# A change to a kernel

A Trainium2 kernel in Tile. Each change is traced through the code before it is run; then its result is given, and at the end why.

## The kernel

This version passes the check below. Parts that the changes do not touch are left out, as marked.

~~~python
import math
from contextlib import ExitStack
import concourse.bass as bass
import concourse.tile as tile
from concourse import mybir
from concourse.masks import make_identity
from concourse._compat import with_exitstack
F32 = mybir.dt.float32
F32R = mybir.dt.float32r
AF = mybir.ActivationFunctionType
ALU = mybir.AluOpType
AX = mybir.AxisListType
PSUM = bass.MemoryType.PSUM
DRAM = bass.MemoryType.DRAM
P = 128
EPS = 1e-5
MASKED_BIAS = -10000.0
MASK_FILL = -1e8
@with_exitstack
def decoder_layer(
    ctx: ExitStack,
    tc: tile.TileContext,
# ... lines 23 to 29 left out
    wq_t: bass.AP,
    bq: bass.AP,
    wk_t: bass.AP,
    bk: bass.AP,
# ... lines 34 to 46 left out
):
    nc = tc.nc
    T, L, E = x.shape
    KV = ctx_t.shape[2]
    M, INNER = w1.shape
    H = 16
    D = E // H
    NC = E // P
    HC = P // D
    NB = L // P
    NT = 4
    N = NT * P
    NU = L // N
    NJ = INNER // 2
# ... lines 61 to 68 stand in the diff
    def all_partitions(src, n, name, pool, dtype=F32):
        t = pool.tile([P, n], dtype, name=name)
        nc.gpsimd.dma_start(out=t, in_=src.partition_broadcast(P))
        return t
    def per_feature(src, name, pool):
        t = pool.tile([P, NC], F32, name=name)
        with nc.allow_non_contiguous_dma(reason="a bias, once"):
            nc.gpsimd.dma_start(out=t, in_=src.rearrange("(c p) -> p c", p=P))
        return t
    def column(src):
        return src.rearrange("(m o) -> m o", o=1)
    def split3(ps, lh, ll, rh, rl, n):
        for c in range(n):
            nc.tensor.matmul(ps, lh(c), rh(c), start=(c == 0), stop=False)
            nc.tensor.matmul(ps, lh(c), rl(c), start=False, stop=False)
            nc.tensor.matmul(ps, ll(c), rh(c), start=False, stop=(c == n - 1))
    ident = const.tile([P, P], F32, name="ident")
    make_identity(nc, ident)
    neg_half = const.tile([P, NT], F32, name="neg_half")
    nc.gpsimd.memset(neg_half, -0.5)
    x1 = [dram.tile([T, P, E], F32, name=f"x1_{b}") for b in range(NB)]
    wq_d = [dram.tile([P, NC, E], F32, name=f"wq_d{i}") for i in range(2)]
    wo_d = [dram.tile([P, NC, E], F32, name=f"wo_d{i}") for i in range(2)]
    win_d = [dram.tile([P, NC, 2 * M], F32, name=f"win_d{i}") for i in range(2)]
    wout_d = [dram.tile([P, E], F32, name=f"wout_d{i}") for i in range(2)]
    kt_d = [dram.tile([E, T * KV], F32, name=f"kt_d{i}") for i in range(2)]
    kx_d = dram.tile([4, T * KV], F32, name="kx_d")
    v_d = dram.tile([KV, T, E], F32, name="v_d")
    bias_d = [dram.tile([P, E], F32, name=f"bias_d{i}") for i in range(2)]
    def layernorm(xt, pool):
        stats = pool.tile([P, NT, 6], F32, name="stats")
        mv = pool.tile([P, NT, 2], F32, name="mv")
# ... lines 101 to 107 stand in the diff
        nc.vector.scalar_tensor_tensor(shift, mv[:, :, 0], -1.0, rstd, ALU.mult, ALU.mult)
        return rstd, shift
# ... lines 110 to 120 stand in the diff
        nc.vector.tensor_tensor(dl, ps, dh, ALU.subtract)
# ... lines 122 to 132 stand in the diff
            if scale == 1.0:
                nc.scalar.copy(dh, st)
                nc.gpsimd.tensor_tensor(dl, st, dh, ALU.subtract)
            else:
                nc.scalar.mul(dh, st, scale)
                nc.vector.scalar_tensor_tensor(dl, st, scale, dh, ALU.mult, ALU.subtract)
# ... lines 139 to 148 stand in the diff
        wol = wts.tile([P, NC, E], F32R, name="wol")
        for i in range(3):
            for c in range(NC):
                cols = slice(i * E, (i + 1) * E)
                split_weight(
                    qkv_wt[c * P : (c + 1) * P, cols], wh[:, c, cols], wl[:, c, cols], SCALE if i == 0 else 1.0
                )
        bqk = all_partitions(qkv_b[0 : 2 * E], 2 * E, "bqk", wts)
        nc.vector.tensor_scalar(bqk[:, 0:E], bqk[:, 0:E], SCALE, None, ALU.mult)
        def folded(bias_v, bias_o, w, name, pool, keep=None):
            bcol = per_feature(bias_v, name + "c", two)
            bc = one.tile([P, NC, P], F32, name="bc")
            nc.vector.tensor_copy(bc, bcol.unsqueeze(2).to_broadcast([P, NC, P]))
            ps = ps_mm.tile([P, E], F32, name="mm")
            for c in range(NC):
                nc.tensor.matmul(ps, bc[:, c, :], w(c), start=(c == 0), stop=(c == NC - 1))
            b = pool.tile([P, E], F32, name=name)
            nc.gpsimd.dma_start(out=b, in_=bias_o.partition_broadcast(P))
            nc.vector.tensor_tensor(b, ps, b, ALU.add)
            return b
        def split_square(src, dst):
            raw = one.tile([P, NC, E], F32, name="raw")
            nc.sync.dma_start(out=raw, in_=src.rearrange("(c p) f -> p c f", p=P))
            for c in range(NC):
                dst(c, raw[:, c, :])
            return lambda c: raw[:, c, :]
        def to_out(c, st):
            nc.scalar.copy(woh[:, c, :], st)
# ... lines 177 to 229 stand in the diff
            nc.vector.tensor_tensor(sc, sc, mx.unsqueeze(2).to_broadcast([P, T, T, H]), ALU.subtract)
            nc.scalar.activation(sc, sc, AF.Exp)
# ... lines 232 to 281 stand in the diff
                    h = stage.tile([P, E], F32R, name="sth")
                    lo = stage.tile([P, E], F32R, name="stl")
                    split_weight(wq_t[c * P : (c + 1) * P, :], h, lo, SCALE)
                    move(nc.sync, out=wq_d[0][:, c, :], in_=h)
                    move(nc.sync, out=wq_d[1][:, c, :], in_=lo)
            elif step == 1:
                def to_dram(c, st):
                    h = stage.tile([P, E], F32R, name="sth")
                    lo = stage.tile([P, E], F32R, name="stl")
                    nc.scalar.copy(h, st)
                    nc.gpsimd.tensor_tensor(lo, st, h, ALU.subtract)
                    move(nc.sync, out=wo_d[0][:, c, :], in_=h)
                    move(nc.sync, out=wo_d[1][:, c, :], in_=lo)
                w = split_square(wo_t, to_dram)
                b = folded(bv, bo, w, "b2_cross", two)
                nc.sync.dma_start(out=bias_d[0], in_=b)
            elif step == 2:
                st = stage.tile([P, NC, 2 * M], F32, name="st512")
                for i in range(2):
                    nc.sync.dma_start(
                        out=st[:, :, i * M : (i + 1) * M], in_=win.rearrange("(c p) m -> p c m", p=P)
# ... lines 303 to 305 left out
                nc.scalar.copy(h, st)
                nc.gpsimd.tensor_tensor(lo, st, h, ALU.subtract)
                move(nc.sync, out=win_d[0], in_=h)
                move(nc.sync, out=win_d[1], in_=lo)
                st = stage.tile([P, E], F32, name="st512")
                for i in range(2):
                    nc.sync.dma_start(out=st[i * M : (i + 1) * M, :], in_=wout)
                h = stage.tile([P, E], F32R, name="sth")
                lo = stage.tile([P, E], F32R, name="stl")
                nc.scalar.copy(h, st)
                nc.gpsimd.tensor_tensor(lo, st, h, ALU.subtract)
                move(nc.sync, out=wout_d[0], in_=h)
                move(nc.sync, out=wout_d[1], in_=lo)
                bcol = two.tile([P, 1], F32, name="b2c")
                nc.gpsimd.dma_start(out=bcol[0:M], in_=column(b2))
                bc = one.tile([P, NC, P], F32, name="bc")
                nc.vector.tensor_copy(bc[0:M, 0, :], bcol[0:M].to_broadcast([M, P]))
                ps = ps_mm.tile([P, E], F32, name="mm")
                nc.tensor.matmul(ps, bc[0:M, 0, :], st[0:M, :], start=True, stop=True)
                b = two.tile([P, E], F32, name="b2_cross")
                nc.gpsimd.dma_start(out=b, in_=bout.partition_broadcast(P))
                nc.vector.tensor_tensor(b, ps, b, ALU.add)
                nc.sync.dma_start(out=bias_d[1], in_=b)
            elif step == 3:
                ct = one.tile([P, NC, T * KV], F32, name="raw")
                nc.sync.dma_start(out=ct, in_=ctx_t.rearrange("(c p) t k -> p c (t k)", p=P))
                mask8 = all_partitions(mask, T * KV, "mask8", one, mybir.dt.uint8)
                valid = one.tile([P, T * KV], F32, name="valid")
                nc.vector.tensor_copy(valid, mask8)
                bk_sb = per_feature(bk, "bk_sb", one)
                fill = stage.tile([P, T * KV], F32, name="st512")
                nc.vector.tensor_scalar(fill, valid, -1.0, -MASK_FILL, ALU.add, ALU.mult)
                h = stage.tile([P, T * KV], F32R, name="sth")
                lo = stage.tile([P, T * KV], F32R, name="stl")
                nc.vector.tensor_copy(h, fill)
                nc.vector.tensor_tensor(lo, fill, h, ALU.subtract)
                move(nc.sync, out=kx_d[0:1, :], in_=h[0:1, :])
                move(nc.sync, out=kx_d[1:2, :], in_=lo[0:1, :])
                ones = stage.tile([P, T * KV], F32R, name="sth")
                nc.vector.tensor_scalar(ones, valid, 0.0, 1.0, ALU.mult, ALU.add)
                move(nc.sync, out=kx_d[2:4, :], in_=ones[0:2, :])
                for f in range(NC):
                    wk = stage.tile([P, NC, P], F32, name="st512")
                    nc.sync.dma_start(
                        out=wk, in_=wk_t[:, f * P : (f + 1) * P].rearrange("(c p) f -> p c f", p=P)
                    )
                    ps = ps_mm.tile([P, T * KV], F32, name="mm")
                    for c in range(NC):
                        nc.tensor.matmul(ps, wk[:, c, :], ct[:, c, :], start=(c == 0), stop=(c == NC - 1))
                    kf = stage.tile([P, T * KV], F32, name="st512")
                    nc.vector.scalar_tensor_tensor(kf, ps, bk_sb[:, f : f + 1], valid, ALU.add, ALU.mult)
                    h = stage.tile([P, T * KV], F32R, name="sth")
                    lo = stage.tile([P, T * KV], F32R, name="stl")
                    nc.vector.tensor_copy(h, kf)
                    nc.gpsimd.tensor_tensor(lo, kf, h, ALU.subtract)
                    move(nc.sync, out=kt_d[0][f * P : (f + 1) * P, :], in_=h)
                    move(nc.sync, out=kt_d[1][f * P : (f + 1) * P, :], in_=lo)
                for f in range(NC):
                    wv = stage.tile([P, NC, P], F32, name="st512")
                    nc.sync.dma_start(
                        out=wv, in_=wv_t[:, f * P : (f + 1) * P].rearrange("(c p) f -> p c f", p=P)
                    )
                    ps = ps_mm.tile([P, T, P], F32, name="mm")
                    for t in range(T):
                        for c in range(NC):
                            nc.tensor.matmul(
                                ps[:, t, :],
                                ct[:, c, t * KV : (t + 1) * KV],
                                wv[:, c, :],
                                start=(c == 0),
                                stop=(c == NC - 1),
                            )
# ... lines 378 to 393 stand in the diff
    def fetched(src, shape, name, dtype=F32R):
# ... lines 395 to 407 stand in the diff
    w1_sb = wts.tile([P, NJ], F32, name="w1_sb")
    b1_sb = wts.tile([P, NJ], F32, name="b1_sb")
    w2_sb = wts.tile([P, NJ], F32, name="w2_sb")
    with nc.allow_non_contiguous_dma(reason="small weights, once"):
        for i in range(2):
            rows = slice(i * M, (i + 1) * M)
            js = slice(i * NJ, (i + 1) * NJ)
            nc.gpsimd.dma_start(out=bin2[rows, :], in_=column(bin_))
# ... lines 416 to 619 stand in the diff
    from concourse.bass_utils import run_bass_kernel_spmd
    def as_is(name):
# ... lines 622 to 627 stand in the diff
        "mask": as_is("mask_BxS2_bf1").view(np.uint8).reshape(-1),
        "qkv_wt": flipped("L0_attn_qkv_w"),
# ... lines 630 to 639 stand in the diff
        "bo": as_is("L0_xattn_bo"),
        "win": as_is("L0_ffn_Win"),
        "bin_": as_is("L0_ffn_bin_"),
        "w1": as_is("L0_ffn_W1"),
        "b1": as_is("L0_ffn_b1"),
        "w2": as_is("L0_ffn_W2"),
        "b2": as_is("L0_ffn_b2"),
        "wout": as_is("L0_ffn_Wout"),
        "bout": as_is("L0_ffn_bout"),
    }
    nc = bacc.Bacc("TRN2", target_bir_lowering=False, num_devices=1)
    arrays, args = {}, []
    for name, a in given.items():
        arrays[f"in_{name}"] = a
        args.append(
            nc.dram_tensor(f"in_{name}", a.shape, mybir.dt.from_np(a.dtype), kind="ExternalInput").ap()
        )
    shape = given["x"].shape
    args.append(nc.dram_tensor("out_0", shape, F32, kind="ExternalOutput").ap())
    with tile.TileContext(nc) as tc:
        decoder_layer(tc, *args)
    r = run_bass_kernel_spmd(nc, [arrays], core_ids=[0])
    return r.results[0]["out_0"]
~~~

## The check

Each version is built for the chip and then run in the instruction-level simulator with its race detector on. The run must end, and the outputs must be finite and agree with the reference within bounds. A version can fail by a data race, a semaphore race, a deadlock, NaN or inf, wrong values, a read of memory that it has not written, or a refusal by the build. The simulator fills memory that was never written with NaN and refuses most reads of bytes that still belong to an earlier tile. Tile gives a tile its slot at its first write; tiles of one tag take their slots in the order in which the code first writes them, while other ready work may be reordered; a deadlock over slots is found when the kernel is built. The race detector takes semaphore waits and drains, with what follows from them, as order. Queue order serves between TensorE's matmuls and transposes, except in the row-tile case below; on another engine it does not order a compute instruction's write after an earlier compute instruction's read, whatever the distance. It also counts as data races, when nothing orders them, two engines on one PSUM bank and 32-partition quadrant, reads included; two matmuls from different row tiles of one tiling mode into one bank and quadrant; and two Pool instructions in which different Q7 cores both read or both write the same 16 partitions, the cores being counted from each operand's start partition. A wait on an engine's compute instruction covers its earlier compute instructions. Most reads of SBUF or PSUM bytes last written under another tensor's name are refused, padding included.

## Change 1, to the kernel above

~~~diff
--- before.py
+++ after.py
@@ -61,8 +61,6 @@
     SCALE = 1.0 / math.sqrt(D)
     const = ctx.enter_context(tc.tile_pool(name="const", bufs=1))
     dram = ctx.enter_context(tc.tile_pool(name="dram", bufs=1, space=DRAM))
-    ps_mm = ctx.enter_context(tc.tile_pool(name="ps_mm", bufs=3, space=PSUM))
-    ps_tr = ctx.enter_context(tc.tile_pool(name="ps_tr", bufs=1, space=PSUM))
     def move(eng, out, in_):
         out, in_ = (a.bitcast(F32) if a.dtype == F32R else a for a in (out, in_))
         eng.dma_start(out=out, in_=in_)
@@ -101,7 +99,7 @@
         rstd = pool.tile([P, NT], F32, name="rstd")
         shift = pool.tile([P, NT], F32, name="shift")
         for i in range(NT):
-            nc.vector.bn_stats(stats[:, i, :], xt[:, i, :])
+            nc.vector.bn_stats(stats[:, i, :], xt[i])
             nc.vector.bn_aggr(mv[:, i, :], stats[:, i, :])
         nc.vector.tensor_scalar(rstd, mv[:, :, 1], EPS, None, ALU.add)
         nc.gpsimd.tensor_tensor(rstd, rstd, neg_half, ALU.pow)
@@ -110,11 +108,11 @@
     def normalised(xt, i, rstd, shift, pool):
         xn = pool.tile([P, E], F32, name="xn")
         nc.scalar.activation(
-            xn, xt[:, i, :], AF.Identity, bias=shift[:, i : i + 1], scale=rstd[:, i : i + 1]
+            xn, xt, AF.Identity, bias=shift[:, i : i + 1], scale=rstd[:, i : i + 1]
         )
         return xn
-    def transposed(dh, dl, src):
-        ps = ps_tr.tile([P, NC, P], F32, name="tr")
+    def transposed(dh, dl, src, pool, name):
+        ps = pool.tile([P, NC, P], F32, name=name)
         for c in range(NC):
             nc.tensor.transpose(ps[:, c, :], src[:, c * P : (c + 1) * P], ident)
         nc.scalar.copy(dh, ps)
@@ -122,11 +120,14 @@
     with ExitStack() as actx:
         wts = actx.enter_context(tc.tile_pool(name="wts", bufs=1))
         stage = actx.enter_context(tc.tile_pool(name="stage", bufs=2))
-        xp = actx.enter_context(tc.tile_pool(name="xp", bufs=2))
+        xp = actx.enter_context(tc.tile_pool(name="xp", bufs=10))
         one = actx.enter_context(tc.tile_pool(name="one", bufs=1))
         two = actx.enter_context(tc.tile_pool(name="two", bufs=2))
         three = actx.enter_context(tc.tile_pool(name="three", bufs=3))
-        ps_a = actx.enter_context(tc.tile_pool(name="ps_a", bufs=4, space=PSUM))
+        ps_mm = actx.enter_context(tc.tile_pool(name="ps_mm", bufs=1, space=PSUM))
+        ps_tr = actx.enter_context(tc.tile_pool(name="ps_tr", bufs=1, space=PSUM))
+        ps_a = actx.enter_context(tc.tile_pool(name="ps_a", bufs=3, space=PSUM))
+        ps_o = actx.enter_context(tc.tile_pool(name="ps_o", bufs=2, space=PSUM))
         def split_weight(src, dh, dl, scale=1.0, use=None, rows=P, n=E):
             st = stage.tile([P, n], F32, name=f"st{n}")
             nc.sync.dma_start(out=st[:rows], in_=src)
@@ -139,10 +140,13 @@
             if use is not None:
                 use(st)
         def load(b):
-            xt = xp.tile([P, T, E], F32, name="xt")
-            nc.sync.dma_start(out=xt, in_=x[:, b * P : (b + 1) * P, :].rearrange("t p e -> p t e"))
-            return xt
-        first = load(0)
+            state[b] = dict(x=[])
+            for t in range(T):
+                xt = xp.tile([P, E], F32, name="xt")
+                nc.sync.dma_start(out=xt, in_=x[t, b * P : (b + 1) * P, :])
+                state[b]["x"].append(xt)
+        state = {}
+        load(0)
         wh = wts.tile([P, NC, 3 * E], F32R, name="wh")
         wl = wts.tile([P, NC, 3 * E], F32R, name="wl")
         woh = wts.tile([P, NC, E], F32R, name="woh")
@@ -177,53 +181,63 @@
             nc.gpsimd.tensor_tensor(wol[:, c, :], st, woh[:, c, :], ALU.subtract)
         w = split_square(out_wt, to_out)
         b1_self = folded(qkv_b[2 * E : 3 * E], out_b, w, "b1_self", wts)
-        def self_attention(b, xt):
-            rstd, shift = layernorm(xt, two)
-            k = two.tile([P, T, E], F32, name="k")
-            v = two.tile([P, 6, E], F32, name="v")
-            vs = [v[:, 0, :], v[:, 1, :], v[:, 3, :], v[:, 4, :]]
-            sc = two.tile([P, T, T, H], F32, name="sc")
-            for t in range(T - 1):
-                nc.gpsimd.memset(sc[:, t, t + 1 :, :], MASKED_BIAS)
-            for t in range(T):
-                xn = normalised(xt, t, rstd, shift, two)
-                nc.gpsimd.tensor_tensor(xt[:, t, :], xt[:, t, :], b1_self, ALU.add)
-                xh = three.tile([P, NC, P], F32R, name="xh")
-                xl = three.tile([P, NC, P], F32R, name="xl")
-                transposed(xh, xl, xn)
-                q = two.tile([P, E], F32, name="q")
-                for i, dst in enumerate((q, k[:, t, :], vs[t])):
-                    ps = ps_a.tile([P, E], F32, name="mma")
-                    cols = slice(i * E, (i + 1) * E)
-                    split3(
-                        ps,
-                        lambda c: xh[:, c, :],
-                        lambda c: xl[:, c, :],
-                        lambda c: wh[:, c, cols],
-                        lambda c: wl[:, c, cols],
-                        NC,
-                    )
-                    if i == 2:
-                        nc.scalar.copy(dst, ps)
-                    else:
-                        nc.vector.tensor_tensor(dst, ps, bqk[:, cols], ALU.add)
-                for s0 in range(0, t + 1, 2):
-                    n = min(2, t + 1 - s0)
-                    prod = two.tile([P, 2, E], F32, name="prod")
-                    nc.vector.tensor_tensor(
-                        prod[:, :n, :],
-                        k[:, s0 : s0 + n, :],
-                        q.unsqueeze(1).to_broadcast([P, n, E]),
-                        ALU.mult,
-                    )
-                    nc.vector.tensor_reduce(
-                        sc[:, t, s0 : s0 + n, :],
-                        prod[:, :n, :].rearrange("p s (h d) -> p s h d", d=D),
-                        AX.X,
-                        ALU.add,
-                    )
-            nc.gpsimd.tensor_tensor(v[:, 2, :], v[:, 3, :], v[:, 4, :], ALU.add)
-            nc.gpsimd.tensor_tensor(v[:, 5, :], v[:, 1, :], v[:, 2, :], ALU.add)
+        def statistics(b):
+            state[b]["ln"] = layernorm(state[b]["x"], two)
+        def front(b, t):
+            s = state[b]
+            rstd, shift = s["ln"]
+            xn = normalised(s["x"][t], t, rstd, shift, two)
+            nc.gpsimd.tensor_tensor(s["x"][t], s["x"][t], b1_self, ALU.add)
+            xh = three.tile([P, NC, P], F32R, name="xh")
+            xl = three.tile([P, NC, P], F32R, name="xl")
+            transposed(xh, xl, xn, ps_tr, "trx")
+            s[t] = (xh, xl)
+        def scores(b, t):
+            s = state[b]
+            if t == 0:
+                s["k"] = two.tile([P, T, E], F32, name="k")
+                s["v"] = two.tile([P, 6, E], F32, name="v")
+                s["sc"] = two.tile([P, T, T, H], F32, name="sc")
+                for i in range(T - 1):
+                    nc.gpsimd.memset(s["sc"][:, i, i + 1 :, :], MASKED_BIAS)
+            k, v, sc = s["k"], s["v"], s["sc"]
+            xh, xl = s[t]
+            q = two.tile([P, E], F32, name="q")
+            for i, dst in enumerate((q, k[:, t, :], v[:, (0, 1, 3, 4)[t], :])):
+                ps = ps_a.tile([P, E], F32, name="mma")
+                cols = slice(i * E, (i + 1) * E)
+                split3(
+                    ps,
+                    lambda c: xh[:, c, :],
+                    lambda c: xl[:, c, :],
+                    lambda c: wh[:, c, cols],
+                    lambda c: wl[:, c, cols],
+                    NC,
+                )
+                if i == 2:
+                    nc.scalar.copy(dst, ps)
+                else:
+                    nc.vector.tensor_tensor(dst, ps, bqk[:, cols], ALU.add)
+            for s0 in range(0, t + 1, 2):
+                n = min(2, t + 1 - s0)
+                prod = two.tile([P, 2, E], F32, name="prod")
+                nc.vector.tensor_tensor(
+                    prod[:, :n, :],
+                    k[:, s0 : s0 + n, :],
+                    q.unsqueeze(1).to_broadcast([P, n, E]),
+                    ALU.mult,
+                )
+                nc.vector.tensor_reduce(
+                    sc[:, t, s0 : s0 + n, :],
+                    prod[:, :n, :].rearrange("p s (h d) -> p s h d", d=D),
+                    AX.X,
+                    ALU.add,
+                )
+            if t == T - 1:
+                nc.gpsimd.tensor_tensor(v[:, 2, :], v[:, 3, :], v[:, 4, :], ALU.add)
+                nc.gpsimd.tensor_tensor(v[:, 5, :], v[:, 1, :], v[:, 2, :], ALU.add)
+        def softmax(b):
+            sc = state[b]["sc"]
             mx = two.tile([P, T, H], F32, name="mx")
             sm = two.tile([P, T, H], F32, name="sm")
             nc.vector.tensor_reduce(mx, sc.rearrange("p t s h -> p t h s"), AX.X, ALU.max)
@@ -232,50 +246,49 @@
             nc.vector.tensor_reduce(sm, sc.rearrange("p t s h -> p t h s"), AX.X, ALU.add)
             nc.vector.reciprocal(sm, sm)
             nc.vector.tensor_tensor(sc, sc, sm.unsqueeze(2).to_broadcast([P, T, T, H]), ALU.mult)
-            for t in range(T):
-                at = two.tile([P, E], F32, name="at")
-                def weighted(eng, dst, s, slot, n=1):
-                    eng.tensor_tensor(
-                        dst.rearrange("p s (h d) -> p (s h) d", d=D),
-                        v[:, slot : slot + n, :].rearrange("p s (h d) -> p (s h) d", d=D),
-                        sc[:, t, s : s + n]
-                        .rearrange("p s h -> p (s h)")
-                        .unsqueeze(2)
-                        .to_broadcast([P, n * H, D]),
-                        ALU.mult,
-                    )
-                if t < 2:
-                    pr = two.tile([P, 2, E], F32, name="prg")
-                    eng = nc.gpsimd
-                    weighted(eng, pr[:, 0:1, :], 0, 0)
-                    weighted(eng, pr[:, 1:2, :], 1, 5 if t == 0 else 1)
-                    eng.tensor_tensor(at, pr[:, 0, :], pr[:, 1, :], ALU.add)
-                    if t == 1:
-                        pr = two.tile([P, 2, E], F32, name="prg")
-                        weighted(eng, pr[:, 0:1, :], 2, 2)
-                        eng.tensor_tensor(at, at, pr[:, 0, :], ALU.add)
-                else:
-                    eng = nc.vector
-                    pr = two.tile([P, 2, E], F32, name="prod")
-                    pr2 = two.tile([P, 2, E], F32, name="prod")
-                    weighted(eng, pr, 0, 0, 2)
-                    weighted(eng, pr2, 2, 3, 2)
-                    eng.tensor_tensor(pr, pr, pr2, ALU.add)
-                    eng.tensor_tensor(at, pr[:, 0, :], pr[:, 1, :], ALU.add)
-                ah = two.tile([P, NC, P], F32R, name="ah")
-                al = two.tile([P, NC, P], F32R, name="al")
-                transposed(ah, al, at)
-                ps = ps_a.tile([P, E], F32, name="mma")
-                split3(
-                    ps,
-                    lambda c: ah[:, c, :],
-                    lambda c: al[:, c, :],
-                    lambda c: woh[:, c, :],
-                    lambda c: wol[:, c, :],
-                    NC,
+        def attend(b, t):
+            s = state[b]
+            v, sc, xt = s["v"], s["sc"], s["x"][t]
+            def weighted(eng, dst, i, slot, n=1):
+                eng.tensor_tensor(
+                    dst.rearrange("p s (h d) -> p (s h) d", d=D),
+                    v[:, slot : slot + n, :].rearrange("p s (h d) -> p (s h) d", d=D),
+                    sc[:, t, i : i + n]
+                    .rearrange("p s h -> p (s h)")
+                    .unsqueeze(2)
+                    .to_broadcast([P, n * H, D]),
+                    ALU.mult,
                 )
-                nc.vector.tensor_tensor(xt[:, t, :], ps, xt[:, t, :], ALU.add)
-            nc.scalar.dma_start(out=x1[b].rearrange("t p e -> p t e"), in_=xt)
+            at = two.tile([P, 1, E], F32, name="at")
+            if t < 2:
+                eng = nc.gpsimd
+                weighted(eng, at, 0, 0)
+                for i, slot in ((1, 5),) if t == 0 else ((1, 1), (2, 2)):
+                    pr = two.tile([P, 1, E], F32, name="prg")
+                    weighted(eng, pr, i, slot)
+                    eng.tensor_tensor(at, at, pr, ALU.add)
+            else:
+                eng = nc.vector
+                pr = two.tile([P, 2, E], F32, name="prod")
+                pr2 = two.tile([P, 2, E], F32, name="prod")
+                weighted(eng, pr, 0, 0, 2)
+                weighted(eng, pr2, 2, 3, 2)
+                eng.tensor_tensor(pr, pr, pr2, ALU.add)
+                eng.tensor_tensor(at[:, 0, :], pr[:, 0, :], pr[:, 1, :], ALU.add)
+            ah = two.tile([P, NC, P], F32R, name="ah")
+            al = two.tile([P, NC, P], F32R, name="al")
+            transposed(ah, al, at[:, 0, :], ps_tr, "tra")
+            ps = ps_o.tile([P, E], F32, name="mmo")
+            split3(
+                ps,
+                lambda c: ah[:, c, :],
+                lambda c: al[:, c, :],
+                lambda c: woh[:, c, :],
+                lambda c: wol[:, c, :],
+                NC,
+            )
+            nc.vector.tensor_tensor(xt, ps, xt, ALU.add)
+            nc.sync.dma_start(out=x1[b][t], in_=xt)
         def prepare_b(step):
             if step == 0:
                 for c in range(NC):
@@ -378,16 +391,35 @@
                     vf = stage.tile([P, T, P], F32, name="st512")
                     nc.scalar.copy(vf, ps)
                     nc.sync.dma_start(out=v_d[:, :, f * P : (f + 1) * P], in_=vf)
-        for b in range(NB):
-            xt = first if b == 0 else load(b)
-            self_attention(b, xt)
-            prepare_b(b - 1)
+        statistics(0)
+        front(0, 0)
+        for b in range(NB + 1):
+            if b + 1 < NB:
+                load(b + 1)
+            for t in range(T):
+                if b < NB:
+                    if t + 1 < T:
+                        front(b, t + 1)
+                    elif b + 1 < NB:
+                        front(b + 1, 0)
+                    scores(b, t)
+                    if t == 1 and b + 1 < NB:
+                        statistics(b + 1)
+                if b > 0:
+                    attend(b - 1, t)
+            if b < NB:
+                softmax(b)
+                prepare_b(b)
     wts = ctx.enter_context(tc.tile_pool(name="wts2", bufs=1))
-    xp = ctx.enter_context(tc.tile_pool(name="xp2", bufs=2))
     xtp = ctx.enter_context(tc.tile_pool(name="xtp", bufs=3))
     one = ctx.enter_context(tc.tile_pool(name="one2", bufs=1))
     two = ctx.enter_context(tc.tile_pool(name="two2", bufs=2))
-    three = ctx.enter_context(tc.tile_pool(name="three2", bufs=3))
+    six = ctx.enter_context(tc.tile_pool(name="six2", bufs=6))
+    four = ctx.enter_context(tc.tile_pool(name="four2", bufs=4))
+    ps_mm = ctx.enter_context(tc.tile_pool(name="ps_mm2", bufs=1, space=PSUM))
+    ps_s = ctx.enter_context(tc.tile_pool(name="ps_s", bufs=2, space=PSUM))
+    ps_o = ctx.enter_context(tc.tile_pool(name="ps_o2", bufs=1, space=PSUM))
+    ps_tr = ctx.enter_context(tc.tile_pool(name="ps_tr2", bufs=1, space=PSUM))
     ps_st = ctx.enter_context(tc.tile_pool(name="ps_st", bufs=1, space=PSUM))
     ps_av = ctx.enter_context(tc.tile_pool(name="ps_av", bufs=1, space=PSUM))
     drot = ctx.enter_context(tc.tile_pool(name="drot", bufs=3, space=DRAM))
@@ -395,13 +427,253 @@
         t = wts.tile(shape, dtype, name=name)
         move(nc.sync, out=t, in_=src)
         return t
+    sel = wts.tile([P, NC, D], F32, name="sel")
+    nc.gpsimd.memset(sel, 0.0)
+    for f in range(NC):
+        nc.gpsimd.memset(sel[:, f, f : f + 1], 1.0)
+    NQ = 3
+    qs = [wts.tile([3 * D + 4, HC, N], F32R, name=f"qs{i}") for i in range(NQ)]
+    for i in range(NQ):
+        nc.vector.memset(qs[i][3 * D : 3 * D + 2].bitcast(F32), 1.0)
+    units = [(t, u) for t in range(T) for u in range(NU)]
+    US = [dict() for _ in units]
+    keys = {}
+    def fetch_keys(t, f):
+        cols = slice(t * KV, (t + 1) * KV)
+        k = one.tile([3 * D + 4, HC, KV], F32R, name=f"ks{f}")
+        for i, src in enumerate((kt_d[0], kt_d[0], kt_d[1])):
+            move(
+                nc.scalar,
+                out=k[i * D : (i + 1) * D],
+                in_=src[f * P : (f + 1) * P, cols].rearrange("(d h) k -> d h k", h=HC),
+            )
+        move(nc.scalar, out=k[3 * D :], in_=kx_d[:, cols].unsqueeze(1).to_broadcast([4, HC, KV]))
+        keys[t, f] = k
+    def front(n, i, tiles, ln, dst):
+        rstd, shift = ln
+        xn = normalised(tiles[i], i, rstd, shift, two)
+        cols = slice(i * P, (i + 1) * P)
+        transposed(dst[0][:, :, cols], dst[1][:, :, cols], xn, ps_tr, "tr")
+    def pair():
+        return xtp.tile([P, NC, N], F32R, name="xh"), xtp.tile([P, NC, N], F32R, name="xl")
+    def queries(n, f):
+        xh, xl = US[n]["xt"]
+        fs = slice(f * P, (f + 1) * P)
+        ps = ps_mm.tile([P, N], F32, name="mm")
+        split3(
+            ps,
+            lambda c: wqh[:, c, fs],
+            lambda c: wql[:, c, fs],
+            lambda c: xh[:, c, :],
+            lambda c: xl[:, c, :],
+            NC,
+        )
+        q = one.tile([P, 2, N], F32R, name="q")
+        nc.scalar.activation(q[:, 0, :], ps, AF.Identity, bias=bq_sb[:, f : f + 1])
+        nc.vector.scalar_tensor_tensor(
+            q[:, 1, :], ps, bq_sb[:, f : f + 1], q[:, 0, :], ALU.add, ALU.subtract
+        )
+        q_d = drot.tile([2, P, N], F32, name="q_d", bufs=8)
+        move(nc.sync, out=q_d.rearrange("r p n -> p r n"), in_=q)
+        US[n][f] = q_d
+    def fetch_queries(n, f):
+        q_s = qs[(n * NC + f) % NQ]
+        by_d = US[n][f].rearrange("r (d h) n -> (r d) h n", h=HC)
+        move(nc.sync, out=q_s[0 : 2 * D], in_=by_d)
+        move(nc.sync, out=q_s[2 * D : 3 * D], in_=by_d[0:D])
+    def maxima(n, f):
+        t, u = units[n]
+        q_s = qs[(n * NC + f) % NQ]
+        k_s = keys[t, f]
+        mx = two.tile([P, HC, NT], F32, name="mx")
+        for i in range(NT):
+            ps = ps_s.tile([P, HC, KV], F32, name="mms")
+            for j in range(HC):
+                nc.tensor.matmul(
+                    ps[:, j, :],
+                    q_s[0 : 3 * D + 2, j, i * P : (i + 1) * P],
+                    k_s[0 : 3 * D + 2, j, :],
+                    start=True,
+                    stop=True,
+                )
+            nc.vector.tensor_reduce(mx[:, :, i], ps, AX.X, ALU.max, negate=True)
+        tr = ps_s.tile([P, HC, KV], F32, name="mms")
+        nm = HC * NT
+        nc.tensor.transpose(tr[0:nm, 0, :], mx.rearrange("p j i -> p (j i)"), ident)
+        mh = one.tile([nm, P], F32R, name="mh")
+        ml = one.tile([nm, P], F32R, name="ml")
+        nc.scalar.copy(mh, tr[0:nm, 0, :])
+        nc.vector.tensor_tensor(ml, tr[0:nm, 0, :], mh, ALU.subtract)
+        for i, src in enumerate((mh, ml)):
+            r = 3 * D + 2 + i
+            move(nc.sync, out=q_s[r : r + 1].rearrange("o j (i n) -> o (j i) n", n=P), in_=src)
+    def values(n, f):
+        t, u = units[n]
+        s = US[n]
+        q_s = qs[(n * NC + f) % NQ]
+        k_s = keys[t, f]
+        if f == 0:
+            s["sum"] = ps_av.tile([P, N], F32, name="psum")
+            s["pa"] = []
+        pav = ps_av.tile([P, N], F32, name="pav")
+        pts = []
+        for j in range(HC):
+            st = ps_st.tile([P, N], F32, name="st")
+            nc.tensor.matmul(st, k_s[:, j, :], q_s[:, j, :], start=True, stop=True)
+            pt = six.tile([P, N], F32, name="pt")
+            nc.scalar.activation(pt, st, AF.Exp)
+            pts.append(pt)
+        for j in range(HC):
+            h = f * HC + j
+            nc.tensor.matmul(
+                pav[j * D : (j + 1) * D, :],
+                v2[:, t, h * D : (h + 1) * D],
+                pts[j],
+                start=True,
+                stop=True,
+            )
+        for j in range(HC):
+            nc.tensor.matmul(
+                s["sum"][j * D : (j + 1) * D, :],
+                sel[:, f, :],
+                pts[j],
+                start=(f == 0),
+                stop=(f == NC - 1),
+            )
+        pa = four.tile([P, N], F32, name="pa", bufs=6)
+        nc.scalar.copy(pa, pav)
+        s["pa"].append(pa)
+    def inverse_sums(n):
+        s = US[n]
+        sm = one.tile([P, N], F32, name="sm")
+        nc.scalar.copy(sm, s["sum"])
+        s_d = drot.tile([P, N], F32, name="s_d")
+        r_d = drot.tile([HC, NC, N], F32, name="r_d")
+        nc.sync.dma_start(out=s_d, in_=sm)
+        K = HC * NC * N // P // HC
+        rs = two.tile([P, HC, K], F32, name="rs")
+        wide = "j f (s k) -> (f s) j k"
+        nc.sync.dma_start(
+            out=rs, in_=s_d.rearrange("(j m) n -> j m n", j=HC)[:, 0:NC, :].rearrange(wide, k=K)
+        )
+        nc.vector.reciprocal(rs, rs)
+        nc.sync.dma_start(out=r_d.rearrange(wide, k=K), in_=rs)
+        s["rb"] = r_d
+    def reload(n):
+        t, u = units[n]
+        s = US[n]
+        s["x2"] = []
+        for i in range(NT):
+            xt = four.tile([P, E], F32, name="x2", bufs=6)
+            nc.sync.dma_start(out=xt, in_=x1[u * NT + i][t])
+            nc.gpsimd.tensor_tensor(xt, xt, b2_cross, ALU.add)
+            s["x2"].append(xt)
+    def divide(n):
+        s = US[n]
+        ah, al = s["at"] = pair()
+        for f in range(NC):
+            if f % 2 == 0:
+                rb = one.tile([P, 2, N], F32, name="rb")
+                for j in range(HC):
+                    nc.sync.dma_start(
+                        out=rb[j * D : (j + 1) * D],
+                        in_=s["rb"][j : j + 1, f : f + 2].to_broadcast([D, 2, N]),
+                    )
+            pa = s["pa"][f]
+            nc.gpsimd.tensor_tensor(pa, pa, rb[:, f % 2, :], ALU.mult)
+            nc.scalar.copy(ah[:, f, :], pa)
+            nc.gpsimd.tensor_tensor(al[:, f, :], pa, ah[:, f, :], ALU.subtract)
+    def project(n, i):
+        s = US[n]
+        ah, al = s["at"]
+        cols = slice(i * P, (i + 1) * P)
+        ps = ps_o.tile([P, E], F32, name="mmo")
+        split3(
+            ps,
+            lambda c: ah[:, c, cols],
+            lambda c: al[:, c, cols],
+            lambda c: woh2[:, c, :],
+            lambda c: wol2[:, c, :],
+            NC,
+        )
+        xt = s["x2"][i]
+        nc.vector.tensor_tensor(xt, ps, xt, ALU.add)
+    def mlp_front(n):
+        s = US[n]
+        s["ln3"] = layernorm(s["x2"], two)
+        dst = pair()
+        for i in range(NT):
+            front(n, i, s["x2"], s["ln3"], dst)
+            nc.gpsimd.tensor_tensor(s["x2"][i], s["x2"][i], b3_mlp, ALU.add)
+        s["x3"] = dst
+    def mlp(n):
+        s = US[n]
+        xh, xl = s["x3"]
+        ps = ps_o.tile([P, N], F32, name="mmo")
+        split3(
+            ps,
+            lambda c: winh[:, c, :],
+            lambda c: winl[:, c, :],
+            lambda c: xh[:, c, :],
+            lambda c: xl[:, c, :],
+            NC,
+        )
+        sv = one.tile([P, N], F32, name="sm")
+        nc.scalar.activation(sv, ps, AF.Identity, bias=bin2)
+        g = two.tile([P, N], F32, name="g")
+        for j in range(NJ):
+            w = slice(j, j + 1)
+            h = two.tile([P, N], F32, name="h")
+            nc.scalar.activation(h, sv, AF.Relu, bias=b1_sb[:, w], scale=w1_sb[:, w])
+            if j == 0:
+                nc.vector.tensor_scalar(g, h, w2_sb[:, w], None, ALU.mult)
+            else:
+                nc.vector.scalar_tensor_tensor(g, h, w2_sb[:, w], g, ALU.mult, ALU.add)
+        gh = one.tile([P, N], F32R, name="gh")
+        gl = one.tile([P, N], F32R, name="gl")
+        nc.scalar.copy(gh, g)
+        nc.gpsimd.tensor_tensor(gl, g, gh, ALU.subtract)
+        s["g"] = (gh, gl)
+    def mlp_out(n):
+        t, u = units[n]
+        s = US[n]
+        gh, gl = s["g"]
+        for i in range(NT):
+            cols = slice(i * P, (i + 1) * P)
+            ps = ps_o.tile([P, E], F32, name="mmo")
+            split3(ps, lambda c: gh[:, cols], lambda c: gl[:, cols], lambda c: wouth, lambda c: woutl, 1)
+            xt = s["x2"][i]
+            nc.vector.tensor_tensor(xt, ps, xt, ALU.add)
+            r0 = u * N + i * P
+            nc.sync.dma_start(out=out[t, r0 : r0 + P, :], in_=xt)
+    NN = len(units)
+    def ln2_load(n):
+        t, u = units[n]
+        s = US[n]
+        s["xin"] = []
+        for i in range(NT):
+            xt = four.tile([P, E], F32, name="xin")
+            nc.sync.dma_start(out=xt, in_=x1[u * NT + i][t])
+            s["xin"].append(xt)
+    def ln2(n, half):
+        s = US[n]
+        if half == 0:
+            s["ln2"] = layernorm(s["xin"], two)
+            s["xt"] = pair()
+        for i in (2 * half, 2 * half + 1):
+            front(n, i, s["xin"], s["ln2"], s["xt"])
+    ln2_load(0)
+    ln2(0, 0)
+    ln2(0, 1)
     wqh, wql = (fetched(wq_d[i], [P, NC, E], f"wq{i}") for i in range(2))
     bq_sb = per_feature(bq, "bq_sb", wts)
     nc.vector.tensor_scalar(bq_sb, bq_sb, SCALE, None, ALU.mult)
+    for f in range(NC):
+        fetch_keys(0, f)
     v2 = fetched(v_d, [KV, T, E], "v2", F32)
     b2_cross = fetched(bias_d[0], [P, E], "b2_cross", F32)
+    woh2, wol2 = (fetched(wo_d[i], [P, NC, E], f"wo{i}") for i in range(2))
     b3_mlp = fetched(bias_d[1], [P, E], "b3_mlp", F32)
-    woh2, wol2 = (fetched(wo_d[i], [P, NC, E], f"wo{i}") for i in range(2))
     winh, winl = (fetched(win_d[i], [P, NC, 2 * M], f"win{i}") for i in range(2))
     wouth, woutl = (fetched(wout_d[i], [P, E], f"wout{i}") for i in range(2))
     bin2 = wts.tile([P, 1], F32, name="bin2")
@@ -416,204 +688,45 @@
             nc.gpsimd.dma_start(out=w1_sb[rows, :], in_=w1[:, js])
             nc.gpsimd.dma_start(out=b1_sb[rows, :], in_=b1[:, js])
             nc.gpsimd.dma_start(out=w2_sb[rows, :], in_=w2[:, js])
-    sel = wts.tile([P, NC, D], F32, name="sel")
-    nc.gpsimd.memset(sel, 0.0)
-    nc.gpsimd.memset(sel[:, 0, :], 1.0)
-    nc.gpsimd.memset(sel[:, 0, 1:NC], 0.0)
-    for f in range(1, NC):
-        nc.gpsimd.memset(sel[:, f, f : f + 1], 1.0)
-    NQ = 3
-    qs = [wts.tile([3 * D + 4, HC, N], F32R, name=f"qs{i}") for i in range(NQ)]
-    for i in range(NQ):
-        nc.vector.memset(qs[i][3 * D : 3 * D + 2].bitcast(F32), 1.0)
-    def fetch_keys(t):
-        ks = []
-        cols = slice(t * KV, (t + 1) * KV)
-        for f in range(NC):
-            k = one.tile([3 * D + 4, HC, KV], F32R, name=f"ks{f}")
-            for i, src in enumerate((kt_d[0], kt_d[0], kt_d[1])):
-                move(
-                    nc.sync,
-                    out=k[i * D : (i + 1) * D],
-                    in_=src[f * P : (f + 1) * P, cols].rearrange("(h d) k -> d h k", d=D),
-                )
-            move(
-                nc.sync,
-                out=k[3 * D :], in_=kx_d[:, cols].unsqueeze(1).to_broadcast([4, HC, KV])
-            )
-            ks.append(k)
-        return ks
-    def layernorm_t(xt):
-        rstd, shift = layernorm(xt, two)
-        xh = xtp.tile([P, NC, N], F32R, name="xh")
-        xl = xtp.tile([P, NC, N], F32R, name="xl")
-        for i in range(NT):
-            xn = normalised(xt, i, rstd, shift, two)
-            cols = slice(i * P, (i + 1) * P)
-            transposed(xh[:, :, cols], xl[:, :, cols], xn)
-        return xh, xl
-    def unit(t, u, ks, count):
-        xt = xp.tile([P, NT, E], F32, name="xt")
-        for i in range(NT):
-            nc.sync.dma_start(out=xt[:, i, :], in_=x1[u * NT + i][t])
-        xh, xl = layernorm_t(xt)
-        for i in range(NT):
-            nc.gpsimd.tensor_tensor(xt[:, i, :], xt[:, i, :], b2_cross, ALU.add)
-        pa = one.tile([P, NC, N], F32, name="pa")
-        psum = ps_av.tile([P, N], F32, name="psum")
-        for f in range(NC):
-            q_s = qs[(count * NC + f) % NQ]
-            fs = slice(f * P, (f + 1) * P)
-            ps = ps_mm.tile([P, N], F32, name="mm")
-            split3(
-                ps,
-                lambda c: wqh[:, c, fs],
-                lambda c: wql[:, c, fs],
-                lambda c: xh[:, c, :],
-                lambda c: xl[:, c, :],
-                NC,
-            )
-            qh = two.tile([P, N], F32R, name="qh")
-            ql = two.tile([P, N], F32R, name="ql")
-            nc.scalar.activation(qh, ps, AF.Identity, bias=bq_sb[:, f : f + 1])
-            nc.vector.scalar_tensor_tensor(ql, ps, bq_sb[:, f : f + 1], qh, ALU.add, ALU.subtract)
-            for i, src in enumerate((qh, ql, qh)):
-                for j in range(HC):
-                    move(
-                        nc.sync,
-                        out=q_s[i * D : (i + 1) * D, j, :], in_=src[j * D : (j + 1) * D, :]
-                    )
-            mx = two.tile([P, HC, NT], F32, name="mx")
-            for i in range(NT):
-                ps = ps_mm.tile([P, HC, KV], F32, name="mm")
-                for j in range(HC):
-                    nc.tensor.matmul(
-                        ps[:, j, :],
-                        q_s[0 : 3 * D + 2, j, i * P : (i + 1) * P],
-                        ks[f][0 : 3 * D + 2, j, :],
-                        start=True,
-                        stop=True,
-                    )
-                nc.vector.tensor_reduce(mx[:, :, i], ps, AX.X, ALU.max, negate=True)
-            tr = ps_tr.tile([P, NC, P], F32, name="tr")
-            nm = HC * NT
-            nc.tensor.transpose(tr[0:nm, 0, :], mx.rearrange("p j i -> p (j i)"), ident)
-            mh = two.tile([nm, P], F32R, name="mh")
-            ml = two.tile([nm, P], F32R, name="ml")
-            nc.scalar.copy(mh, tr[0:nm, 0, :])
-            nc.vector.tensor_tensor(ml, tr[0:nm, 0, :], mh, ALU.subtract)
-            for i, src in enumerate((mh, ml)):
-                r = 3 * D + 2 + i
-                move(
-                    nc.sync,
-                    out=q_s[r : r + 1].rearrange("o j (i n) -> o (j i) n", n=P),
-                    in_=src,
-                )
-            pav = ps_av.tile([P, N], F32, name="pav")
-            pts = []
-            for g in range(HC // 2):
-                st = ps_st.tile([P, 2, N], F32, name="st")
-                for j in range(2):
-                    nc.tensor.matmul(
-                        st[:, j, :], ks[f][:, g * 2 + j, :], q_s[:, g * 2 + j, :], start=True, stop=True
-                    )
-                pt = three.tile([P, 2, N], F32, name="pt")
-                nc.scalar.activation(pt, st, AF.Exp)
-                pts.append(pt)
-            for j in range(HC):
-                h = f * HC + j
-                nc.tensor.matmul(
-                    pav[j * D : (j + 1) * D, :],
-                    v2[:, t, h * D : (h + 1) * D],
-                    pts[j // 2][:, j % 2, :],
-                    start=True,
-                    stop=True,
-                )
-            for j in range(HC):
-                nc.tensor.matmul(
-                    psum[j * D : (j + 1) * D, :],
-                    sel[:, f, :],
-                    pts[j // 2][:, j % 2, :],
-                    start=(f == 0),
-                    stop=(f == NC - 1),
-                )
-            nc.scalar.copy(pa[:, f, :], pav)
-        sm = one.tile([P, N], F32, name="sm")
-        nc.scalar.copy(sm, psum)
-        s_d = drot.tile([HC, NC, N], F32, name="s_d")
-        r_d = drot.tile([HC, NC, N], F32, name="r_d")
-        for j in range(HC):
-            nc.sync.dma_start(out=s_d[j], in_=sm[j * D : j * D + NC, :])
-        rs = two.tile([P, HC * NC * N // P], F32, name="rs")
-        wide = dict(p=P)
-        nc.sync.dma_start(out=rs, in_=s_d.rearrange("j f n -> (j f n)").rearrange("(p m) -> p m", **wide))
-        nc.vector.reciprocal(rs, rs)
-        nc.sync.dma_start(out=r_d.rearrange("j f n -> (j f n)").rearrange("(p m) -> p m", **wide), in_=rs)
-        ah = xtp.tile([P, NC, N], F32R, name="xh")
-        al = xtp.tile([P, NC, N], F32R, name="xl")
-        for g in range(NC // 2):
-            fs = slice(g * 2, g * 2 + 2)
-            rb = two.tile([P, 2, N], F32, name="rb")
-            for j in range(HC):
-                nc.sync.dma_start(
-                    out=rb[j * D : (j + 1) * D],
-                    in_=r_d[j : j + 1, fs, :].to_broadcast([D, 2, N]),
-                )
-            nc.gpsimd.tensor_tensor(pa[:, fs, :], pa[:, fs, :], rb, ALU.mult)
-            nc.scalar.copy(ah[:, fs, :], pa[:, fs, :])
-            nc.vector.tensor_tensor(al[:, fs, :], pa[:, fs, :], ah[:, fs, :], ALU.subtract)
-        for i in range(NT):
-            cols = slice(i * P, (i + 1) * P)
-            ps = ps_mm.tile([P, E], F32, name="mm")
-            split3(
-                ps,
-                lambda c: ah[:, c, cols],
-                lambda c: al[:, c, cols],
-                lambda c: woh2[:, c, :],
-                lambda c: wol2[:, c, :],
-                NC,
-            )
-            nc.vector.tensor_tensor(xt[:, i, :], ps, xt[:, i, :], ALU.add)
-        xh, xl = layernorm_t(xt)
-        for i in range(NT):
-            nc.gpsimd.tensor_tensor(xt[:, i, :], xt[:, i, :], b3_mlp, ALU.add)
-        ps = ps_mm.tile([P, N], F32, name="mm")
-        split3(
-            ps,
-            lambda c: winh[:, c, :],
-            lambda c: winl[:, c, :],
-            lambda c: xh[:, c, :],
-            lambda c: xl[:, c, :],
-            NC,
-        )
-        s = one.tile([P, N], F32, name="sm")
-        nc.scalar.activation(s, ps, AF.Identity, bias=bin2)
-        g = two.tile([P, N], F32, name="g")
-        for j in range(NJ):
-            w = slice(j, j + 1)
-            h = two.tile([P, N], F32, name="h")
-            nc.scalar.activation(h, s, AF.Relu, bias=b1_sb[:, w], scale=w1_sb[:, w])
-            if j == 0:
-                nc.vector.tensor_scalar(g, h, w2_sb[:, w], None, ALU.mult)
-            else:
-                nc.vector.scalar_tensor_tensor(g, h, w2_sb[:, w], g, ALU.mult, ALU.add)
-        gh = one.tile([P, N], F32R, name="gh")
-        gl = one.tile([P, N], F32R, name="gl")
-        nc.scalar.copy(gh, g)
-        nc.vector.tensor_tensor(gl, g, gh, ALU.subtract)
-        for i in range(NT):
-            cols = slice(i * P, (i + 1) * P)
-            ps = ps_mm.tile([P, E], F32, name="mm")
-            split3(ps, lambda c: gh[:, cols], lambda c: gl[:, cols], lambda c: wouth, lambda c: woutl, 1)
-            nc.vector.tensor_tensor(xt[:, i, :], ps, xt[:, i, :], ALU.add)
-            r0 = u * N + i * P
-            nc.sync.dma_start(out=out[t, r0 : r0 + P, :], in_=xt[:, i, :])
-    count = 0
-    for t in range(T):
-        ks = fetch_keys(t)
-        for u in range(NU):
-            unit(t, u, ks, count)
-            count += 1
+    last = NN * NC
+    for step in range(-6, last + 13):
+        def at(ahead):
+            k = step + ahead
+            return divmod(k, NC) if 0 <= k < last else (None, None)
+        def starts(ahead):
+            n, f = at(ahead)
+            return n if f == 0 else None
+        n, f = at(0)
+        if n is not None:
+            maxima(n, f)
+        n, f = at(-1)
+        if n is not None:
+            values(n, f)
+            t, u = units[n]
+            if u == NU - 1 and t + 1 < T:
+                fetch_keys(t + 1, f)
+        n, f = at(1)
+        if n is not None:
+            fetch_queries(n, f)
+        n, f = at(6)
+        if n is not None:
+            queries(n, f)
+        for ahead, do in (
+            (-5, (inverse_sums, reload)),
+            (-6, (divide,)),
+            (-7, (lambda n: project(n, 0), lambda n: project(n, 1))),
+            (-8, (lambda n: project(n, 2), lambda n: project(n, 3))),
+            (-9, (mlp_front,)),
+            (-10, (mlp,)),
+            (-12, (mlp_out,)),
+            (9, (ln2_load,)),
+            (8, (lambda n: ln2(n, 0),)),
+            (7, (lambda n: ln2(n, 1),)),
+        ):
+            n = starts(ahead)
+            if n is not None and not (ahead > 0 and n == 0):
+                for d in do:
+                    d(n)
 def kernel(**inputs):
     import numpy as np
     import concourse.bacc as bacc
@@ -622,6 +735,10 @@
         return np.ascontiguousarray(inputs[name])
     def flipped(name):
         return np.ascontiguousarray(np.transpose(np.asarray(inputs[name])))
+    def by_d(a):
+        a = np.asarray(a)
+        lead = a.shape[:-1]
+        return np.ascontiguousarray(np.swapaxes(a.reshape(*lead, 4, 4, 32), -1, -2).reshape(*lead, 512))
     given = {
         "x": as_is("x"),
         "ctx_t": np.ascontiguousarray(np.transpose(np.asarray(inputs["ctx_1024"]), (2, 0, 1))),
@@ -630,10 +747,10 @@
         "qkv_b": as_is("L0_attn_qkv_b"),
         "out_wt": flipped("L0_attn_out_w"),
         "out_b": as_is("L0_attn_out_b"),
-        "wq_t": flipped("L0_xattn_Wq"),
-        "bq": as_is("L0_xattn_bq"),
-        "wk_t": flipped("L0_xattn_Wk"),
-        "bk": as_is("L0_xattn_bk"),
+        "wq_t": by_d(flipped("L0_xattn_Wq")),
+        "bq": by_d(as_is("L0_xattn_bq")),
+        "wk_t": by_d(flipped("L0_xattn_Wk")),
+        "bk": by_d(as_is("L0_xattn_bk")),
         "wv_t": flipped("L0_xattn_Wv"),
         "bv": as_is("L0_xattn_bv"),
         "wo_t": flipped("L0_xattn_Wo"),
~~~

### Trace

1. The diff in order.
   - The head drops `ps_mm` (3) and `ps_tr` (1). `layernorm` and `normalised` take lists of [P, E] tiles; `transposed` takes a pool and a name.
   - Phase A pools: `xp` 10, `ps_mm` 1, `ps_tr` 1 with tags `trx` and `tra`, `ps_a` 3, `ps_o` 2.
   - `load` fills `state`; attention splits into `statistics`, `front`, `scores`, `softmax`, `attend`; `prg` and `at` are reshaped; the driver pipelines blocks.
   - Phase B pools: `six`, `four`, `ps_mm2` 1, `ps_s` 2, `ps_o2` 1, `ps_tr2` 1, `ps_st` 1, `ps_av` 1 with two tags.
   - `unit` becomes stage functions driven by a step loop; `sel` memsets, the `by_d` host permutation and the key layout `(d h)` change.

2. PSUM space. Phase A: 1 + 2 + 3 + 2 = 8 banks. Phase B: `mm` 1, `mms` 2, `mmo` 1, `tr` 1, `st` 1, `psum` 1, `pav` 1 = 8. The Trainium skill gives 8 banks, so both phases fit exactly.

3. SBUF, phase A, bytes per partition (E = 512, T = 4, T*KV = 512). `wts` 71680; `stage` 3 x 2048 x 2 = 12288; `xp` 10 x 2048 = 20480; `one` 12832; `three` 12288; const 544. `two`: seven tags of 2048 (xn, q, at, prg, ah, al, b2_cross), k 8192, v 12288, prod 4096, sc 1024, mx and sm 512, small ones 288 = 40736, twice 81472. Total 211584 against about 208 KiB. The new `xp` costs 4096 more and `prg` 4096 less, so the total is unmoved.

4. SBUF, phase B. `wts2` about 78336 without the small columns, `xtp` 49152, `one2` 23552, `two2` about 13312, `six` 12288, `four` 6 + 6 + 4 tiles = 32768, const 544: about 209952. The three [P, NJ] columns depend on INNER, which is not printed; roughly 3 KB remains for them, so the total cannot be completed.

5. Phase A slots. Does `xp` with 10 starve? At the start of iteration b, blocks b-1 and b hold 8 tiles, and `load(b + 1)` gets two at once. Tiles 2 and 3 wait for `attend(b - 1, 0)` and `attend(b - 1, 1)`. `statistics(b + 1)` is written before `attend(b - 1, 1)`, but that attend uses `at`, `prg`, `tra`, `mmo`, none held by the statistics. Ready work may pass, so there is no cycle. `k`, `v`, `sc` have two slots for blocks b-1 and b; `xh` has three for t and t+1.

6. `prepare_b(b)` now runs after `softmax(b)`, steps 0 to NB-1, where formerly it ran from -1. All steps still run before phase B reads their DRAM tiles, whose tile dependencies order the loads.

7. Key and query layout. `by_d` swaps (h, d) to (d, h) within each 128 of `wq`, `bq`, `wk`, `bk`; `fetch_keys` reads `"(d h) k -> d h k"` and `fetch_queries` `"r (d h) n -> (r d) h n"`. Both sides agree. `sel[:, f, f]` puts the sum for f in row 32j + f, and `inverse_sums` takes rows 0 to 3 of each j. Values are consistent.

8. Schedule of phase B, NC = 4. `starts(a)` fires when step + a = 4n. So `values(n, f)` is at 4n+f+1, `inverse_sums` and `reload` at 4n+5, `divide` at 4n+6, `project` 0, 1 at 4n+7 and 2, 3 at 4n+8, `mlp_front` at 4n+9, `mlp` at 4n+10, `mlp_out` at 4n+12.

9. `psum` has one slot. Does `values(n+1, 0)`, at 4n+5 and written before `inverse_sums(n)` in that step, block it? The new sum matmul waits for `nc.scalar.copy(sm, s["sum"])` of unit n. That copy needs only unit n's matmuls and the `sm` slot, last held by `mlp(n-2)`. It can be scheduled ahead, so this is delay, not a cycle. `pa` with 6: unit n's four plus two of n+1 before `divide(n)` frees them in step 4n+6; exact.

10. `x2` has 6 slots: `four.tile([P, E], F32, name="x2", bufs=6)`. Unit 0 takes four at step 5. Their last access is `nc.sync.dma_start(out=out[t, r0 : r0 + P, :], in_=xt)` in `mlp_out(0)`, step 12. `reload(1)` at step 9 takes slots five and six for i = 0, 1. Its tile i = 2 must wait for `mlp_out(0)`, i = 0.

11. Can `mlp_out(0)` get there? At step 12 the list runs `(-8, project 2, project 3)` before `(-12, (mlp_out,))`. Hence `project(1, 2)` is written before `mlp_out(0)`, and both use `ps_o.tile([P, E], F32, name="mmo")` of `ps_o2`, `bufs=1`. Tiles of one tag are first written in code order, so `project(1, 2)` owns the only `mmo` bank first.
   - Its matmuls read only `ah`, `al`, `woh2`, `wol2`, so they can run.
   - Its release needs `nc.vector.tensor_tensor(xt, ps, xt, ALU.add)` with xt = `x2[2]` of unit 1.
   - That tile's load needs a slot released by `mlp_out(0)`, i = 0.
   - That needs an `mmo` tile after `project(1, 2)` lets go.
   The ring closes. Reordering other work cannot open it, since every edge is data, slot release or tag order.

12. Could unit 0's `x2` be released sooner? `mlp_front(0)` only reads it and adds `b3_mlp`; `mlp_out` still adds into it and stores it. Does unit 1 exist? `units` holds T x NU with T = 4, so at least four, and `project(1, 2)` runs at step 12. Both hold.

13. Remaining places. `qs` with three buffers serves fetch k+1, maxima k, values k-1. `q_d`, in DRAM, is written at lead 6 and read at lead 1. `xh`/`xl` with three covers `ln2`, `divide`, `mlp_front`: at step 9 the live pairs are unit 3's, unit 4's and `x3` of unit 0. Pool instructions touch SBUF only. No other fault was found.

14. Weighing. The slot ring over `x2` (6) and `mmo` (1) does not depend on timing and is met when the kernel is built, before any simulated access. The forecast is a deadlock at step 12 between `project(1, 2)`, `reload(1)` and `mlp_out(0)`.

Verdict before the run: it deadlocks (chance of passing: 6 in 100).

### Result

The version deadlocked.

~~~text
DeadlockException: Deadlock detected!
Tile x2_8276 (needed by I-8277, InstDMACopy from kernel.py::568) is waiting for a slot of tag 'x2' (without tag= or offset=, a tile's tag is its name) of pool 'four2' (bufs=6); all of that tag's slots are held by x2_7787, x2_7790, x2_7793, x2_7796, x2_8270, x2_8273.
Tile mmo_8715 (needed by I-8716, InstMatmult from kernel.py::80) is waiting for a slot of tag 'mmo' (without tag= or offset=, a tile's tag is its name) of pool 'ps_o2' (bufs=1); all of that tag's slots are held by mmo_8701.
Tile ks0_11301 (needed by I-11302, InstDMACopy from kernel.py::66) is waiting for a slot of tag 'ks0' (without tag= or offset=, a tile's tag is its name) of pool 'one2' (bufs=1); all of that tag's slots are held by ks0_8849.
Tile ks1_11482 (needed by I-11483, InstDMACopy from kernel.py::66) is waiting for a slot of tag 'ks1' (without tag= or offset=, a tile's tag is its name) of pool 'one2' (bufs=1); all of that tag's slots are held by ks1_9030.
Tile pa_9181 (needed by I-9182, InstTensorCopy from kernel.py::544) is waiting for a slot of tag 'pa' (without tag= or offset=, a tile's tag is its name) of pool 'four2' (bufs=6); all of that tag's slots are held by pa_8239, pa_8415, pa_8563, pa_8679, pa_8847, pa_9028.
Tile ks2_11635 (needed by I-11636, InstDMACopy from kernel.py::66) is waiting for a slot of tag 'ks2' (without tag= or offset=, a tile's tag is its name) of pool 'one2' (bufs=1); all of that tag's slots are held by ks2_9183.
Tile pav_9277 (needed by I-9294, InstMatmult from kernel.py::528) is waiting for a slot of tag 'pav' (without tag= or offset=, a tile's tag is its name) of pool 'ps_av' (bufs=1); all of that tag's slots are held by pav_9156.
Tile xin_9240 (needed by I-9241, InstDMACopy from kernel.py::656) is waiting for a slot of tag 'xin' (without tag= or offset=, a tile's tag is its name) of pool 'four2' (bufs=4); all of that tag's slots are held by xin_8617, xin_8619, xin_9236, xin_9238.
[cut]
~~~

## Trying a fix

Steps 10 and 11 found it: x2_8276 is the third x2 tile of `reload(1)`, mmo_8701 belongs to `project(1, 2)`, and mmo_8715 to `project(1, 3)`. `mlp_out` must be written before the same step's projections; six `x2` slots then suffice, with no added space.

~~~diff
--- before.py
+++ after.py
@@ -716,8 +716,8 @@
             (-6, (divide,)),
             (-7, (lambda n: project(n, 0), lambda n: project(n, 1))),
+            (-12, (mlp_out,)),
             (-8, (lambda n: project(n, 2), lambda n: project(n, 3))),
             (-9, (mlp_front,)),
             (-10, (mlp,)),
-            (-12, (mlp_out,)),
             (9, (ln2_load,)),
             (8, (lambda n: ln2(n, 0),)),
~~~

In step 12 `mlp_out(0)` now gets `mmo` first. It needs only `g` and unit 0's `x2`, so its stores free slots for `reload(1)`, tiles 2 and 3, and `project(1, 2)` follows. Later units repeat this every four steps. Space and bank counts stay as they were. The three `xh`/`xl` pairs and six `pa` tiles still suffice by count. The remaining risk is a race or value fault never reached before. Chance of passing: 85 in 100.

The patched version passed the check.

The pass confirms that the new order closes the slot ring, though the patched version was not run on a chip. The patch cures the fault for the check: it reorders stages and gives up none of the change. "needs only `g` and unit 0's `x2`" leaves out `wouth` and `woutl`, which `mlp_out` reads too. Eight `x2` slots would also break the ring, but two more tiles add 4096 bytes to the 209952 of step 4, which is over the roughly 212,800 that a partition has.

## Why change 1 failed

Tiles of one tag take their slots in the order in which the code first writes them; the check states this rule, and ready work on other tags cannot change it. A stage that frees a slot therefore must not be written behind stages that take every slot of a tag it needs and keep them until that slot is free.

Before the change, `unit` finished its additions into `xt` and its stores before the next unit was written, so no projection of a later unit stood in front of them.

On a chip. The build stops while the instructions are being ordered, so no program exists and nothing reaches a chip.

The trace in hindsight. Steps 10 and 11 decided it, and both hold.

Step 1 is false in one detail: `layernorm` takes a list of [P, E] tiles, but `normalised` takes a single one, as in `normalised(s["x"][t], t, rstd, shift, two)`. Nothing later rests on it.

The sums in steps 3 and 4 recount to 211584 and 209952 bytes. Step 4 left its total open because INNER is not printed. The patched version adds no tile and passed the build, so the space doubt is settled: both phases fit.

The count of six in step 9 also fits: four `pa` tiles of unit 2 and two of unit 3 are held. That wait followed from the ring, since `divide(2)` takes its `xtp` pair behind `mlp_front(1)`, and it went with the ring although `bufs=6` was kept.

To carry over. When serial stages are turned into a software pipeline in Tile, list for each tag with fewer slots than the overlapping units need which later stage frees a slot, and check that this stage is not written behind stages that hold every slot of another tag it needs while they wait for the tile being loaded.
